# A change to a kernel

A Trainium2 kernel in raw Bass. Each change is traced through the code before it is run; then its result is given, and at the end why.

## The inputs

From the reference program:

~~~python
kernel_name = 'mk_seq_preln_d1_jaxref_r4_5a07e1'
~~~

The reference program's inputs, by name, type and shape:

~~~text
L0_attn_x: float32 [8, 1024, 256]
L0_attn_W_q: float32 [256, 256]
L0_attn_W_k: float32 [256, 256]
L0_attn_W_v: float32 [256, 256]
L0_attn_W_o: float32 [256, 256]
L0_attn_log_c: float32 []
L0_attn_beta: float32 []
L0_attn_attention_bias: float32 []
L0_ffn_kernel: bfloat16 [256, 256]
L0_ffn_input_scale: float32 [1]
L0_ffn_kernel_scale: float32 [1]
L0_ffn_bias: bfloat16 [256]
~~~

## The kernel

This version passes the check below. Parts that the changes do not touch are left out, as marked.

~~~python
import math
from contextlib import ExitStack
import concourse.bass as bass
from concourse import mybir
ALU = mybir.AluOpType
ACT = mybir.ActivationFunctionType
AX = mybir.AxisListType
F32 = mybir.dt.float32
BF16 = mybir.dt.bfloat16
I32 = mybir.dt.int32
P = 128
ACT_SET = "natural_log_exp_and_others"
EPS = 1e-5
# ... lines 14 to 17 left out
B, S, D = 8, 1024, 256
H, DH = 16, 16
HG, HPG = 4, 4
GT = 4
GTOK = GT * P
NG = B * S // GTOK
KT = S // P
RD = 18
RU = 19
HB = 32
# ... lines 28 to 30 left out
STEPS = HG * KT
N = NG * STEPS
UNIT = 4
RING = 4
# ... lines 35 to 37 left out
PROJECT_SLOTS = 35
# ... lines 39 to 68 left out
def hold(eng, passed):
    eng.sem_inc(passed, 1)
def _sb(nc, ctx, name, shape, dt=F32):
    return ctx.enter_context(nc.sbuf_tensor(name, shape, dt))
def _sem(nc, ctx, name):
    return ctx.enter_context(nc.semaphore(name))
def emit_setup(nc, g):
    with ExitStack() as ctx:
        def sb(name, shape, dt=F32):
            return _sb(nc, ctx, name, shape, dt)
# ... lines 79 to 86 left out
        w_in, s_in, k_in = (_sem(nc, ctx, n) for n in ("w_in", "s_in", "k_in"))
        consts, wt_ps, sc_ps, wt_done = (_sem(nc, ctx, n) for n in ("consts", "wt_ps", "sc_ps", "wt_done"))
        v_steps, a_steps, to_act, to_dve, g_steps = (
            _sem(nc, ctx, n) for n in ("v_steps", "a_steps", "to_act", "to_dve", "g_steps"))
        with nc.Block() as block:
# ... lines 92 to 100 left out
            def _(pool):
# ... lines 102 to 104 left out
                step.mark(pool.memset(g.sel[:, :], 0.0))
# ... lines 106 to 111 left out
                for h in range(HPG):
                    ins = pool.affine_select(out=g.sel[:, :], in_=g.sel[:, :], compare_op=ALU.not_equal, fill=1.0,
                                             base=-(HB * h + RU - 1), pattern=[[0, P]], channel_multiplier=1)
                    if h < HPG - 1:
# ... lines 116 to 119 left out
            def _(pe):
                pe.wait_ge(consts, 5)
                pe.wait_ge(s_in, 16 * 6)
                pe.matmul(g.ps[:, 0, 0:5], ones_r[:, :], srow[:, 0:5], start=True, stop=True).then_inc(sc_ps, 1)
                pe.matmul(g.ps[:, 1, 0:D], ones_rb[:, :], brow[:, :], start=True, stop=True).then_inc(sc_ps, 1)
                pe.wait_ge(w_in, 16 * 4)
                for k in range(4):
                    for oc in range(2):
                        for dc in range(2):
                            ins = pe.transpose(g.ps[:, 2 + k, dc * D + oc * P:dc * D + oc * P + P],
# ... lines 130 to 132 left out
            def _(act):
# ... lines 134 to 139 left out
                act.activation(t[:, 10:12], t[:, 8:10], ACT.Ln, bias=1.0).then_inc(to_dve, 1)
                do(2, t[:, 12:13], g.C_SP, ACT.Ln)
                act.wait_ge(to_dve, 3)
                act.activation(t[:, 13:14], t[:, 12:13], ACT.Exp, scale=0.5).then_inc(to_dve, 1)
                do(3, t[:, 16:17], t[:, 15:16], ACT.Ln, bias=1.0)
                act.activation(t[:, 17:18], t[:, 15:16], ACT.Ln, scale=-1.0, bias=1.0).then_inc(to_dve, 1)
                act.activation(g.EAB, t[:, 18:19], ACT.Exp).then_inc(to_dve, 1)
                for k in range(4):
                    act.wait_ge(wt_ps, k + 1)
                    dst = g.wT[:, :, k * D:(k + 1) * D] if k < 3 else g.woT[:, :, :]
                    act.activation(dst, g.ps[:, 2 + k, :].rearrange("p (c o) -> p c o", c=2),
                                   ACT.Copy).then_inc(wt_done, 1)
            @block.vector
            def _(v):
                step = Steps(v, v_steps, 0)
                v.wait_ge(sc_ps, 2)
                step(v.tensor_copy(t[:, 0:5], g.ps[:, 0, 0:5]))
                v.tensor_copy(g.bias_b[:, :], g.ps[:, 1, 0:D])
# ... lines 158 to 172 left out
                step(v.tensor_scalar(t[:, 14:15], g.ISQC, -EPS, None, ALU.add))
# ... lines 174 to 203 left out
def at(table, slot, half):
    return [key for key, where in table.items() if where == (slot, half) or (half, where) == (1, (slot, BOTH))]
def begun(table, slot):
    return [key for key, where in table.items() if where == (slot, BOTH)]
# ... lines 208 to 210 left out
def project_stage(nc, ctx, g, a, uses):
    def sb(name, shape, dt=F32):
        return _sb(nc, ctx, name, shape, dt)
# ... lines 214 to 216 left out
    xnT = sb("xnT", [P, 2, GTOK])
# ... lines 218 to 222 left out
    rows = sb("rows", [P, 2, GT, H, HB])
# ... lines 224 to 227 left out
    (x_in, xn_rdy, n_rdy, e_rdy, v_rdy, rows_rdy, amax_rdy, amax_r_rdy, d_steps, o_steps) = (
        _sem(nc, ctx, "pr_" + n) for n in (
# ... lines 230 to 238 left out
    def sync(sp, n, k):
        if k == 0 and n == 0:
            sp.dma_start(xt[:, :, :], g.x_g[0]).then_inc(x_in, 16)
        if k == 6 and n + 1 < NG:
            sp.wait_ge(a.b7_filled, uses.after(("X", n, 1)))
            sp.dma_start(xt[:, :, :], g.x_g[n + 1]).then_inc(x_in, 16)
        if k == 34:
            b, u = n // 2, n % 2
            toks = slice(u * GTOK, (u + 1) * GTOK)
            kts = slice(u * GT, (u + 1) * GT)
            sp.wait_ge(a.b7_copied, uses.after(("R", n, 7)))
            sp.dma_start(g.q_d[b, :, :, toks], a.q_T[:, n % 3]).then_inc(a.stored, 16)
            sp.dma_start(g.k_d[b, :, :, toks], a.k_T[:, b % 2, :, toks]).then_inc(a.stored, 16)
            sp.wait_ge(v_rdy, 2 * n + 2)
            sp.dma_start(g.v_d[b, :, kts, :], a.vals[:, b % 2, kts].rearrange("p k c r -> p k (c r)")).then_inc(
                a.stored, 16)
            sp.wait_ge(rows_rdy, 2 * n + 2)
            sp.dma_start(g.rk_d[b, :, :, kts], a.rk[:, b % 2, :, kts]).then_inc(a.stored, 16)
    def tensor(pe, n, key, part=None):
        kind, i = key
        bank = g.ps[:, 7, :]
        if part != 1:
            if uses.before((kind, n, i)):
                pe.wait_ge(a.b7_copied, uses.before((kind, n, i)))
            if kind == "X" and i == 0:
                pe.wait_ge(xn_rdy, n + 1)
            if kind == "R" and i % HG == 0:
                pe.wait_ge(rows_rdy, 2 * n + i // HG + 1)
# ... lines 267 to 269 left out
        elif kind == "M":
# ... lines 271 to 274 left out
        elif kind == "R":
            qk, hg = i // HG, i % HG
            for t in halves(part, range(GT)):
                ins = pe.transpose(bank[:, t * P:(t + 1) * P],
                                   rows[:, qk, t, hg * HPG:(hg + 1) * HPG, :].rearrange("p h r -> p (h r)"),
                                   g.ident[:, :])
        elif i == 0:
# ... lines 282 to 286 left out
        if part != 0:
            ins.then_inc(a.b7_filled, 1)
    def copy(v, n, key):
        kind, i = key
        b, u = n // 2, n % 2
        bank = g.ps[:, 7, :]
        v.wait_ge(a.b7_filled, uses.after((kind, n, i)))
        if kind == "X":
            v.tensor_copy(xnT[:, i, :], bank).then_inc(a.b7_copied, 1)
        elif kind == "M":
            t, half = i // 2, i % 2
            v.tensor_copy(qkv[:, t, 24 * half:24 * (half + 1), :].rearrange("p h d -> p (h d)"),
                          bank[:, 0:384]).then_inc(a.b7_copied, 1)
        elif kind == "R":
            qk, hg = i // HG, i % HG
            if i == 0 and n >= 3:
                v.wait_ge(a.pv_done, STEPS * (n - 2))
                v.wait_ge(a.stored, 64 * n)
            if qk == 0:
                v.tensor_copy(a.q_T[:, n % 3, hg, :], bank).then_inc(a.b7_copied, 1)
            else:
                v.tensor_copy(a.k_T[:, b % 2, hg, u * GTOK:(u + 1) * GTOK], bank).then_inc(a.b7_copied, 1)
        elif i == 0:
            v.tensor_reduce(amax_r[:, :], bank[0:2 * H, 0:P], AX.X, ALU.max).then_inc(amax_r_rdy, 1)
            v.wait_ge(amax_r_rdy, n + 1)
            v.sem_inc(a.b7_copied, 1)
        else:
# ... lines 314 to 316 left out
            v.sem_inc(a.b7_copied, 1)
# ... lines 318 to 320 left out
            for j, (uq, uk) in enumerate(pairs):
                step.mark(v.tensor_reduce(prod[:, j, 0:HG], prod[:, j, :].rearrange("p (g h) -> p g h", g=HG), AX.X,
                                          ALU.max))
            step.settle()
            for j, (uq, uk) in enumerate(pairs):
                o = ((2 * b + uq) * 2 + uk) * HG
                step.mark(v.tensor_scalar(a.opens[:, o:o + HG], prod[:, j, 0:HG], EPS, None, ALU.is_gt))
            step.settle()
            assert step.n == (4 if u == 0 else 10)
            v.sem_inc(a.open_rdy, 1)
    def scalar(act, n, k):
        if k == 19:
            act.wait_ge(n_rdy, n + 1)
            act.activation(e[:, :, :], nrm[:, :, :], ACT.Exp, scale=g.M2SC).then_inc(e_rdy, 1)
    def vector(v, n, k):
        b, u = n // 2, n % 2
        step = Steps(v, d_steps, 3 + PER * n + sum(count for slot, count in OWN.items() if slot < k))
        yqk, ssqk = y[:, :, 0:2 * H], ss[:, :, 0:2 * H]
        if k == 0:
# ... lines 340 to 346 left out
            step(v.tensor_scalar(veps[:, :], mv[:, :, 1], EPS, None, ALU.add))
# ... lines 348 to 355 left out
        if k in (9, 11, 13, 16):
            t = {9: 0, 11: 1, 13: 2, 16: 3}[k]
            v.wait_ge(a.b7_copied, uses.after(("M", n, 2 * t + 1)))
# ... lines 359 to 361 left out
            if t == GT - 1:
                step(v.tensor_scalar(ss[:, :, :], ss[:, :, :], EPS * EPS, None, ALU.max))
# ... lines 364 to 369 left out
        if k == 19:
            step(v.tensor_scalar(vg[:, :, :], y[:, :, 2 * H:], g.ZS, 1.0, ALU.mult, ALU.min))
            step(v.tensor_scalar(vg[:, :, :], vg[:, :, :], g.EAB, None, ALU.mult))
            if b >= 2:
                v.wait_ge(a.pv_done, 2 * STEPS * (b - 1))
                v.wait_ge(a.stored, 64 * n)
            for odd in range(2):
                v.tensor_tensor(a.vals[:, b % 2, u * GT:(u + 1) * GT, :, VW * odd:VW * odd + DH],
                                qkv[:, :, 2 * H + odd::2, :],
                                vg[:, :, odd::2].unsqueeze(3).broadcast_to([P, GT, H // 2, DH]),
# ... lines 380 to 394 left out
        if k == 22:
            if n >= 4:
                v.wait_ge(a.stored, 64 * n)
# ... lines 398 to 402 left out
        if k == 23:
            for qk in range(2):
                v.tensor_tensor(rows[:, qk, :, :, 0:DH], qkv[:, :, qk * H:(qk + 1) * H, :],
                                f[:, :, qk * H:(qk + 1) * H].unsqueeze(3).broadcast_to([P, GT, H, DH]),
# ... lines 407 to 412 left out
def finish_stage(nc, ctx, g, prefix, on, b7_filled, b7_copied, uses):
    def sb(name, shape, dt=F32):
        return _sb(nc, ctx, prefix + name, shape, dt)
# ... lines 416 to 418 left out
    ocT = sb("ocT", [P, 2, GTOK])
# ... lines 420 to 427 left out
    (f_in, oc_rdy, xq_rdy, yb_rdy, res_rdy, res_out, steps_v) = (_sem(nc, ctx, prefix + n) for n in (
        "in", "oc", "xq", "yb", "res", "out", "steps_v"))
    psb = g.ps[:, 7, :].bitcast(BF16)
# ... lines 431 to 440 left out
    def tensor(pe, n, key, part=None):
        kind, i = key
        bank = g.ps[:, 7, :]
        if part != 1:
            if uses.before((kind, n, i)):
                pe.wait_ge(b7_copied, uses.before((kind, n, i)))
# ... lines 447 to 454 left out
        elif kind == "W":
# ... lines 456 to 460 left out
        elif kind == "Q":
            for dc in halves(part, range(2)):
                for t in range(GT):
                    ins = pe.transpose(psb[:, dc * GTOK + t * P:dc * GTOK + (t + 1) * P],
# ... lines 465 to 471 left out
        if part != 0:
            ins.then_inc(b7_filled, 1)
    def copy(v, n, key):
        kind, i = key
        bank = g.ps[:, 7, :]
        v.wait_ge(b7_filled, uses.after((kind, n, i)))
        two = slice(2 * i, 2 * i + 2)
        if kind == "T":
            v.tensor_copy(ocT[:, i, :], bank).then_inc(b7_copied, 1)
        elif kind == "W":
# ... lines 482 to 484 left out
                    v.wait_ge(res_out, 16 * n)
            v.tensor_tensor(x1[:, two, :].rearrange("p t d -> p (t d)"),
                            xt[:, two, :].rearrange("p t d -> p (t d)"), bank, ALU.add).then_inc(b7_copied, 1)
        elif kind == "Q":
            v.tensor_copy(xqT[:, :, :], psb.rearrange("p (c n) -> p c n", c=2)).then_inc(b7_copied, 1)
        else:
            v.tensor_scalar(yb[:, two, :].rearrange("p t d -> p (t d)"), bank, g.S_OUT, None,
                            ALU.mult).then_inc(b7_copied, 1)
    def vector(v, n, k, on_rdy=None):
        step = Steps(v, steps_v, PER * n + sum(count for slot, count in OWN.items() if slot < k))
        if k == 3:
            if on_rdy is not None:
                v.wait_ge(*on_rdy)
            step(v.tensor_tensor(sq[:, :, :, :], on[:, :, :, :], on[:, :, :, :], ALU.mult))
        if k == 4:
            step(v.tensor_reduce(ss[:, :, :], sq[:, :, :, :], AX.X, ALU.add))
            step(v.tensor_scalar(ss[:, :, :], ss[:, :, :], EPS * EPS, None, ALU.max))
        if k == 6:
            root_guess(v, step, ss[:, :, :], y[:, :, :])
            newton(v, step, ss[:, :, :], y[:, :, :], y2[:, :, :], 3)
            step(v.tensor_scalar(y[:, :, :], y[:, :, :], g.ZS, 1.0, ALU.mult, ALU.min))
        if k == 8:
            v.tensor_tensor(scaled[:, :, :, :].rearrange("p t h d -> p (t h) d"),
                            on[:, :, :, :].rearrange("p t h d -> p (t h) d"),
                            y[:, :, :].rearrange("p t h -> p (t h)").unsqueeze(2).broadcast_to([P, GT * H, DH]),
                            ALU.mult).then_inc(oc_rdy, 1)
        if k == 20:
            v.wait_ge(b7_copied, uses.after(("W", n, 1)))
            for t in range(GT):
                step.mark(v.bn_stats(stats[:, t, :], x1[:, t, :]))
            step.settle()
            for t in range(GT):
                step.mark(v.bn_aggr(mv[:, t, :], stats[:, t, :]))
            step.settle()
            step(v.tensor_scalar(veps[:, :], mv[:, :, 1], EPS, None, ALU.add))
        if k == 21:
            root_guess(v, step, veps[:, :], rstd[:, :])
            newton(v, step, veps[:, :], rstd[:, :], rtmp[:, :], 3)
        if k == 22:
            for t in range(GT):
                step.mark(v.tensor_scalar(xb[:, t, :], x1[:, t, :], mv[:, t, 0:1], rstd[:, t:t + 1],
                                          ALU.subtract, ALU.mult))
            step.settle()
        if k == 23:
            step(v.tensor_scalar(vf, xb[:, :, :].rearrange("p t d -> p (t d)"), g.INV_SIN, None, ALU.mult))
            step(v.tensor_scalar(sp1.bitcast(I32), vf.bitcast(I32), 0x7F800000, None, ALU.bitwise_and))
        if k == 24:
            step(v.tensor_scalar(sp1, sp1, 2.0 ** -6, 1.5 * 2.0 ** 20, ALU.max, ALU.mult))
            step(v.tensor_tensor(sp2, vf, sp1, ALU.add))
        if k == 25:
            v.tensor_tensor(xq[:, :, :].rearrange("p t d -> p (t d)"), sp2, sp1, ALU.subtract).then_inc(xq_rdy, 1)
        if k == 27:
            step(v.tensor_reduce(rmax[:, :], xt[:, :, :], AX.X, ALU.max, apply_absolute_value=True))
            step(v.tensor_scalar(rmax[:, :], rmax[:, :], FLT_MAX / 464.001, 0.0, ALU.mult, ALU.mult))
        if k == 32:
            v.wait_ge(b7_copied, uses.after(("Y", n, 1)))
            step(v.tensor_tensor(yb[:, :, :], yb[:, :, :], g.bias_b[:, :].unsqueeze(1).broadcast_to([P, GT, D]),
                                 ALU.add))
            for t in range(GT):
                ins = v.scalar_tensor_tensor(x1[:, t, :], yb[:, t, :], rmax[:, t:t + 1], x1[:, t, :],
                                             ALU.add, ALU.add)
            ins.then_inc(res_rdy, 1)
        assert step.n == OWN.get(k, 0), (k, step.n)
    p = Shared()
    p.sync, p.tensor, p.copy, p.vector, p.stored, p.oc_rdy = sync, tensor, copy, vector, res_out, oc_rdy
    return p
def emit_layer(nc, g):
    with ExitStack() as ctx:
        def sb(name, shape, dt=F32):
            return _sb(nc, ctx, name, shape, dt)
        a = Shared()
        a.q_T = sb("q_T", [P, 3, HG, GTOK])
        a.k_T = sb("k_T", [P, 2, HG, S])
        a.vals = sb("vals", [P, 2, KT, H // 2, PW])
        a.rk = sb("rk", [P, 2, H, KT])
        a.opens = sb("opens", [1, NG * 2 * HG], I32)
        rqb = sb("rqb", [P, HPG, GTOK])
        U = sb("U", [P, RING, HPG, GTOK])
        OTs = sb("OTs", [P, GTOK])
        den = sb("den", [P, GT * HPG])
# ... lines 565 to 577 stand in the diff
            if s % KT == SUM_STEPS % KT and half == 0:
                x = HG * G + (s - SUM_STEPS) // KT
                if 0 <= x < NG * HG and G < NG:
                    found.append(("S", x // HG, x % HG))
            found += [(kind, n, i) for n, k in finished(G, s) for kind, i in at(FINISH_USES, k, half)]
            found += [(kind, n, i) for n, k in projected(G, s) for kind, i in at(PROJECT_USES, k, half)]
            return found
        def projected(G, s):
            return [(n, k) for n, k in ((G + 2, s + EARLY), (G + 3, s + EARLY - STEPS))
                    if n < NG and 0 <= k < PROJECT_SLOTS]
        def finished(G, s):
            return [(n, k) for n, k in ((G - 2, s + STEPS), (G - 1, s)) if n >= 0 and 0 <= k < FINISH_SLOTS]
        LEAD = PROJECT_LAG + PROJECT_SLOTS
        LAGS = 0, PROJECT_LAG, LEAD - EARLY
        def before_steps(k):
            return [(n, k - lag) for n, lag in enumerate(LAGS) if 0 <= k - lag < PROJECT_SLOTS]
        def use_before_steps(k, half):
            return [(kind, n, i) for n, slot in before_steps(k) for kind, i in at(PROJECT_USES, slot, half)]
        uses = Uses()
        for k in range(LEAD):
            for half in range(2):
                for key in use_before_steps(k, half):
                    uses.add(key)
        first_use = {}
        for n in range(N):
            first_use[n] = len(uses.place)
            for half in range(2):
                for key in in_step(n // STEPS, n % STEPS, half):
                    uses.add(key)
        LAST = NG - 1
        after = [(n, k) for s in range(FINISH_SLOTS) for n, k in ((LAST - 1, s + STEPS), (LAST, s))
                 if k < FINISH_SLOTS]
        tail = [(kind, n, i) for n, k in after for half in range(2) for kind, i in at(FINISH_USES, k, half)]
        tail.insert(0, ("S", LAST, HG - 1))
        for key in tail:
            uses.add(key)
        project = project_stage(nc, ctx, g, a, uses)
        finish = finish_stage(nc, ctx, g, "fi_", on, a.b7_filled, a.b7_copied, uses)
        def split(n):
            return n // STEPS, (n % STEPS) // KT, n % KT
        def banks(n):
            return (2 if n % 2 else 0), 1
        def place(n, h):
            return (h + 2) % HPG if n % 2 else h
        def chunk(n):
            return g.ps[:, 2 * (n % 2):2 * (n % 2) + 4, :].rearrange("p b n -> p (b n)")
        def opened(n):
            G, hg, kt = split(n)
            return (G * 2 + kt // UNIT) * HG + hg
        def flags_of(n):
            G, hg, kt = split(n)
            return max(G, 2 * (G // 2) + kt // UNIT) + 1
# ... lines 630 to 640 stand in the diff
                        project.sync(sp, m, k)
                for m, k in after:
                    finish.sync(sp, m, k)
                sp.wait_ge(a.stored, 64 * NG)
                sp.wait_ge(finish.stored, 16 * NG)
            @block.tensor
            def _(pe):
                def distances(n, second):
                    if n >= N:
                        return
                    G, hg, kt = split(n)
                    b, pair = G // 2, banks(n)[second]
                    if not second:
# ... lines 654 to 662 stand in the diff
                                        a.q_T[HB * h:HB * h + RD, G % 3, hg, :], start=True, stop=True)
                    if second:
                        ins.then_inc(d_rdy, 1)
                def values(n):
                    G, hg, kt = split(n)
                    b = G // 2
                    pe.wait_ge(exp_done, n + 1)
                    pe.wait_ge(project.v_rdy, 2 * (2 * b + kt // 4 + 1))
                    if kt == 0 and n >= KT:
                        pe.wait_ge(ot_done, n // KT)
                    for h in range(HPG):
                        ins = pe.matmul(g.ps[HB * h:HB * h + VW, 6, :], a.vals[:, b % 2, kt, (hg * HPG + h) // 2, DH * (h % 2):DH * (h % 2) + VW],
                                        U[:, n % RING, place(n, h), :], start=kt == 0, stop=kt == KT - 1)
                    ins.then_inc(pv_done, 1)
                def turn_sums(G, hg):
                    x = HG * G + hg
                    pe.wait_ge(a.b7_copied, uses.before(("S", G, hg)))
                    pe.wait_ge(ot_done, x + 1)
                    for t in range(GT):
                        ins = pe.transpose(g.ps[:, 7, t * P:(t + 1) * P], OTs[:, t * P:(t + 1) * P], g.ident[:, :])
                    ins.then_inc(a.b7_filled, 1)
                def use(kind, n, i, part=None):
                    if kind == "S":
                        turn_sums(n, i)
                    elif (kind, i) in FINISH_USES:
                        finish.tensor(pe, n, (kind, i), part)
                    else:
                        project.tensor(pe, n, (kind, i), part)
# ... lines 691 to 713 stand in the diff
                            use(*key)
                distances(0, 0)
                distances(0, 1)
# ... lines 717 to 724 stand in the diff
                    both = [(kind, m, i) for m, k in projected(G, s) for kind, i in begun(PROJECT_USES, k)]
                    both += [(kind, m, i) for m, k in finished(G, s) for kind, i in begun(FINISH_USES, k)]
                    for key in in_step(G, s, 0):
                        use(*key)
                    for key in both:
                        use(*key, 0)
                    unused = not in_step(G, s, 0) + in_step(G, s, 1)
                    if unused:
                        keep_busy(first_use[n])
                    if n >= 1:
                        values(n - 1)
                    for key in in_step(G, s, 1):
                        use(*key, 1 if key in both else None)
                    if unused:
                        keep_busy(first_use[n])
                values(N - 1)
                for key in tail:
                    use(*key)
                pe.wait_ge(max_steps, 4)
                pe.wait_ge(a.b7_copied, len(uses.place))
                pe.matmul(g.ps[0:1, 7, 0:1], red[:, 0:1], ones_c[:, :], start=True, stop=True).then_inc(flag_ps, 1)
            @block.scalar
            def _(act):
                act.preload_act_table_set(ACT_SET)
# ... lines 749 to 770 stand in the diff
                for k in range(LEAD):
                    for n, slot in before_steps(k):
                        project.scalar(act, n, slot)
                for n0 in range(0, N, UNIT):
                    o = opened(n0)
                    act.wait_ge(a.open_rdy, flags_of(n0))
                    hold(act, passed_act)
                    is_open = act.value_load(a.opens[0:1, o:o + 1], min_val=0, max_val=1)
                    with act.If(is_open > 0):
# ... lines 780 to 786 stand in the diff
                v.memset(a.vals[:, :, :, :, DH:VW], 0.0).then_inc(zeroed, 1)
                v.wait_ge(zeroed, 1)
                for kt in range(KT):
                    for half in range(2):
                        ones = a.vals[half * 64:half * 64 + 64, :, kt, :, DH + 2 * kt + half]
# ... lines 792 to 798 stand in the diff
                    for h in range(HPG):
                        ins = v.tensor_scalar(U[:, n % RING, place(n, h), :], rqb[:, h, :],
# ... lines 801 to 818 stand in the diff
                        v.wait_ge(a.b7_filled, uses.after(("S", (x - 1) // HG, (x - 1) % HG)))
                    v.tensor_copy(OTs[:, :], g.ps[:, 6, :]).then_inc(ot_done, 1)
                def normalise(G, hg):
                    x = HG * G + hg
                    step = Steps(v, sum_steps, 2 * x)
                    pairs = g.ps[:, 7, :].rearrange("p (a r) -> p a r", r=2 * VW)
                    sums = pairs[:, :, DH:DH + 2 * NS].rearrange("p a (b r) -> p a b r", b=2)
                    v.wait_ge(a.b7_filled, uses.after(("S", G, hg)))
                    step(v.tensor_reduce(den[:, :].rearrange("p (a b) -> p a b", b=2), sums, AX.X, ALU.add))
                    v.tensor_reduce(cm[:, x:x + 1], pairs[:, :, DH:DH + 2 * NS], AX.XY, ALU.max)
                    step(v.reciprocal(den[:, :], den[:, :]))
                    for odd in range(2):
                        v.tensor_tensor(on[:, :, hg * HPG + odd:(hg + 1) * HPG:2, :],
                                        pairs[:, :, odd * (2 * VW - DH):odd * (2 * VW - DH) + DH].rearrange(
                                            "p (t c) r -> p t c r", t=GT),
                                        den[:, odd::2].rearrange("p (t c) -> p t c", t=GT).unsqueeze(3).broadcast_to(
                                            [P, GT, HPG // 2, DH]), ALU.mult).then_inc(on_done, 1)
                    v.wait_ge(on_done, 2 * x + 2)
                    v.sem_inc(a.b7_copied, 1)
                def copy(kind, n, i):
                    if kind == "S":
                        normalise(n, i)
                    elif (kind, i) in FINISH_USES:
                        finish.copy(v, n, (kind, i))
                    else:
                        project.copy(v, n, (kind, i))
                def unit(n0, is_open):
                    for n in range(n0, n0 + UNIT):
# ... lines 847 to 852 stand in the diff
                            copy_sums(n // KT - 1)
                        for key in in_step(G, s, 1):
                            copy(*key)
                        for m, k in finished(G, s):
                            finish.vector(v, m, k)
                        for m, k in projected(G, s):
                            project.vector(v, m, k)
                for k in range(LEAD):
                    for half in range(2):
                        for key in use_before_steps(k, half):
                            copy(*key)
                    for n, slot in before_steps(k):
                        project.vector(v, n, slot)
                for n0 in range(0, N, UNIT):
                    o = opened(n0)
                    v.wait_ge(a.open_rdy, flags_of(n0))
# ... lines 869 to 880 stand in the diff
                copy_sums(NG * HG - 1)
                normalise(LAST, HG - 1)
                for m, k in after:
                    for half in range(2):
                        for kind, i in at(FINISH_USES, k, half):
                            copy(kind, m, i)
                    finish.vector(v, m, k)
                v.wait_ge(past_rdy, 1)
                v.tensor_scalar(red[:, 1:2], g.NEGB, -EXPONENT_MAX / THETA_MAX, None, ALU.is_lt).then_inc(max_steps, 1)
                v.tensor_reduce(red[:, 0:1], cm[:, :], AX.X, ALU.max).then_inc(max_steps, 1)
                v.wait_ge(max_steps, 2)
                v.tensor_scalar(red[:, 0:1], red[:, 0:1], past[:, :], None, ALU.is_gt).then_inc(max_steps, 1)
                v.wait_ge(max_steps, 3)
                v.tensor_tensor(red[:, 0:1], red[:, 0:1], red[:, 1:2], ALU.add).then_inc(max_steps, 1)
                v.wait_ge(flag_ps, 1)
                v.tensor_copy(g.flag[:, :], g.ps[0:1, 7, 0:1]).then_inc(max_steps, 1)
def emit_general(nc, g):
    with ExitStack() as ctx:
        def sb(name, shape, dt=F32):
            return _sb(nc, ctx, name, shape, dt)
        Qs, Ks = sb("Qs", [HB, P]), sb("Ks", [HB, S])
        Vs, Rs = sb("Vs", [P, KT, DH + 1]), sb("Rs", [P, KT])
        ones_s, diag = sb("ones_s", [P, P]), sb("diag", [P, KT, P])
        rqc, least, shift = sb("rqc", [P, 1]), sb("least", [P, 1]), sb("shift", [P, 1])
        X, Z, T = sb("X", [P, S]), sb("Z", [P, S]), sb("T", [P, S])
        WT = sb("WT", [P, KT, P])
        Og, rsum = sb("Og", [P, DH]), sb("rsum", [P, 1])
        gin, p_rdy, v_rdy, a_rdy, gout = (_sem(nc, ctx, "ge_" + n) for n in ("in", "p_rdy", "v_rdy", "a_rdy", "out"))
        passed_sp = _sem(nc, ctx, "ge_passed_sp")
        gv, ga, ga_ones = (_sem(nc, ctx, "ge_" + n) for n in ("v_steps", "a_steps", "ones"))
        GIN = 16 * 4
        def steps(eng, body, stored=None):
            needed = eng.value_load(g.flag[0:1, 0:1], min_val=0, max_val=2 * P)
            with eng.If(needed > 0):
                with eng.Fori(0, B) as b:
                    with eng.Fori(0, HG) as hg:
                        with eng.Fori(0, HPG // 2) as c:
                            with eng.Fori(0, 2) as odd:
                                with eng.Fori(0, KT) as t:
                                    body(b, hg, c, odd, t, (((b * HG + hg) * 2 + c) * 2 + odd) * KT + t)
                if stored is not None:
                    eng.wait_ge(stored, 16 * (B * H * KT + 1))
        with nc.Block() as block:
            @block.sync
            def _(sp):
                def body(b, hg, c, odd, t, n):
                    sp.wait_ge(gout, 16 * (n + 1))
                    hold(sp, passed_sp)
                    sp.dma_start(Qs[0:RU, :], g.q_d[bass.ds(b, 1), bass.ds((c * 2 + odd) * HB, RU), bass.ds(hg, 1),
                                                    bass.ds(t * P, P)].rearrange("a r c s -> (a r) (c s)")).then_inc(gin, 16)
                    sp.dma_start(Ks[0:RU, :], g.k_d[bass.ds(b, 1), bass.ds((c * 2 + odd) * HB, RU), bass.ds(hg, 1), :].rearrange(
                        "a r c s -> (a r) (c s)")).then_inc(gin, 16)
                    sp.dma_start(Vs[:, :, 0:DH], g.v_d[bass.ds(b, 1), :, :, bass.ds((hg * 2 + c) * PW + odd * VW, DH)].rearrange(
                        "a p k d -> (a p) k d")).then_inc(gin, 16)
                    sp.dma_start(Rs[:, :], g.rk_d[bass.ds(b, 1), :, bass.ds((hg * 2 + c) * 2 + odd, 1), :].rearrange(
                        "a p d k -> (a p) (d k)")).then_inc(gin, 16)
                    sp.wait_ge(v_rdy, 8 * n + 8)
                    hold(sp, passed_sp)
                    sp.dma_start(g.o_d[bass.ds(b, 1), bass.ds(t, 1), :, bass.ds(((hg * 2 + c) * 2 + odd) * DH, DH)].rearrange(
                        "a c p d -> (a c p) d"), Og[:, :]).then_inc(gout, 16)
                sp.sem_inc(gout, 16)
                steps(sp, body, gout)
            @block.tensor
            def _(pe):
                def body(b, hg, c, odd, t, n):
                    pe.wait_ge(gin, GIN * (n + 1))
                    pe.wait_ge(v_rdy, 8 * n + 1)
                    for half in range(2):
                        ks = slice(half * 512, (half + 1) * 512)
                        pe.matmul(g.ps[:, half, :], Qs[0:RD, :], Ks[0:RD, ks], start=True, stop=True)
                        pe.matmul(g.ps[:, 2 + half, :], ones_s[:, :],
                                  diag[:, 4 * half:4 * half + 4, :].rearrange("p k q -> p (k q)"),
                                  start=True, stop=True)
                    pe.matmul(g.ps[:, 4, 0:1], Qs[0:RU, :], g.sel[0:RU, 0:1], start=True, stop=True).then_inc(p_rdy, 1)
                    pe.wait_ge(a_rdy, 3 * n + 3)
                    for k in range(KT):
                        ins = pe.transpose(g.ps[:, 5 + k // 4, (k % 4) * P:(k % 4 + 1) * P], Z[:, k * P:(k + 1) * P],
                                           g.ident[:, :])
                    ins.then_inc(p_rdy, 1)
                    pe.wait_ge(v_rdy, 8 * n + 7)
                    for k in range(KT):
                        ins = pe.matmul(g.ps[:, 7, 0:DH + 1], WT[:, k, :], Vs[:, k, :], start=k == 0, stop=k == KT - 1)
# ... lines 963 to 965 left out
            def _(act):
                act.preload_act_table_set(ACT_SET)
                def body(b, hg, c, odd, t, n):
                    act.wait_ge(v_rdy, 8 * n + 4)
                    act.activation(T[:, :], Z[:, :], ACT.Ln).then_inc(ga, 1)
                    act.wait_ge(ga, n + 1)
                    act.activation(Z[:, :], T[:, :], ACT.Exp, scale=0.5).then_inc(a_rdy, 1)
                    act.wait_ge(v_rdy, 8 * n + 5)
                    act.activation(X[:, :], T[:, :], ACT.Ln).then_inc(a_rdy, 1)
                    act.wait_ge(v_rdy, 8 * n + 6)
                    act.wait_ge(a_rdy, 3 * n + 2)
                    act.activation(Z[:, :], X[:, :], ACT.Exp, scale=g.NEGB, bias=shift[:, :]).then_inc(a_rdy, 1)
                steps(act, body)
            @block.vector
            def _(v):
# ... lines 981 to 985 left out
                def body(b, hg, c, odd, t, n):
                    step = Steps(v, gv, 7 * n)
                    v.wait_ge(gin, GIN * (n + 1))
                    for k in range(KT):
# ... lines 990 to 992 left out
                    v.tensor_copy(rqc[:, :], g.ps[:, 4, 0:1]).then_inc(v_rdy, 1)
                    v.wait_ge(v_rdy, 8 * n + 2)
                    step(v.tensor_scalar(T[:, :], g.ps[:, 2:4, :].rearrange("p a k -> p (a k)"), rqc[:, :], 1.0 / EPS,
                                         ALU.mult, ALU.min))
                    step(v.tensor_tensor(T[:, :], T[:, :], g.ps[:, 0:2, :].rearrange("p a k -> p (a k)"), ALU.mult))
                    step(v.tensor_scalar(X[:, :], T[:, :], -2.0, 1.0, ALU.mult, ALU.add))
                    v.tensor_scalar(X[:, :], X[:, :], 1.0 + EPS, None, ALU.max).then_inc(v_rdy, 1)
# ... lines 1000 to 1007 left out
                    v.sem_inc(v_rdy, 1)
                    v.wait_ge(p_rdy, 3 * n + 2)
                    v.tensor_copy(WT[:, :, :].rearrange("p k q -> p (k q)"),
                                  g.ps[:, 5:7, :].rearrange("p a k -> p (a k)")).then_inc(v_rdy, 1)
                    v.wait_ge(p_rdy, 3 * n + 3)
                    step(v.reciprocal(rsum[:, :], g.ps[:, 7, DH:DH + 1]))
                    v.tensor_scalar(Og[:, :], g.ps[:, 7, 0:DH], rsum[:, :], None, ALU.mult).then_inc(v_rdy, 1)
                steps(v, body)
def emit_finish_again(nc, g):
    with ExitStack() as ctx:
        b7_filled, b7_copied, o_in = (_sem(nc, ctx, "rf_" + n) for n in ("filled", "copied", "o_in"))
        on = _sb(nc, ctx, "rf_on", [P, GT, H, DH])
# ... lines 1020 to 1025 left out
        finish = finish_stage(nc, ctx, g, "rf_", on, b7_filled, b7_copied, uses)
        def groups(eng, group):
            needed = eng.value_load(g.flag[0:1, 0:1], min_val=0, max_val=2 * P)
            with eng.If(needed > 0):
                for n in range(NG):
                    group(n)
                if eng is nc.sync:
                    eng.wait_ge(finish.stored, 16 * NG)
# ... lines 1034 to 1061 left out
def layer_kernel(nc, x, W_q, W_k, W_v, W_o, log_c, beta, attention_bias, ffn_w, input_scale, kernel_scale,
# ... lines 1063 to 1069 left out
    g.q_d = nc.dram_tensor("q_scratch", [B, P, HG, S], F32, kind="Internal").ap()
    g.k_d = nc.dram_tensor("k_scratch", [B, P, HG, S], F32, kind="Internal").ap()
    g.v_d = nc.dram_tensor("v_scratch", [B, P, KT, H // 2 * PW], F32, kind="Internal").ap()
    g.rk_d = nc.dram_tensor("rk_scratch", [B, P, H, KT], F32, kind="Internal").ap()
    g.o_d = nc.dram_tensor("o_scratch", [B, KT, P, D], F32, kind="Internal").ap()
    with ExitStack() as root:
        def sb(name, shape, dt=F32):
            return root.enter_context(nc.sbuf_tensor(name, shape, dt))
        g.ident = sb("ident", [P, P])
        g.ident_b = sb("ident_b", [P, P], BF16)
        g.sel = sb("sel", [P, P])
# ... lines 1081 to 1085 left out
        g.ps = root.enter_context(nc.psum_tensor("ps", [P, 8, 512], F32))
# ... lines 1087 to 1112 left out
~~~

## The check

Each version is built for the chip and then run in the instruction-level simulator with its race detector on. The run must end, and the outputs must be finite and agree with the reference within bounds. A version can fail by a data race, a semaphore race, a deadlock, NaN or inf, wrong values, a read of memory that it has not written, or a refusal by the build. The simulator fills memory that was never written with NaN and refuses most reads of bytes that still belong to an earlier tile.

## Change 1, to the kernel above

~~~diff
--- before.py
+++ after.py
@@ -565,13 +565,13 @@
         on = sb("on", [P, GT, H, DH])
         cm = sb("cm", [P, NG * HG])
         past, red, ones_c = sb("past", [P, 1]), sb("red", [P, 2]), sb("ones_c", [P, 1])
-        names = ("d_rdy", "ln_done", "exp_done", "pv_done", "ot_done", "on_done", "zeroed", "open_rdy", "b7_filled",
-                 "b7_copied", "stored", "bc_rdy", "rqb_rdy", "m_rdy", "clamped", "past_rdy", "sum_steps", "max_steps",
-                 "flag_ps")
-        (d_rdy, ln_done, exp_done, a.pv_done, ot_done, on_done, zeroed, a.open_rdy, a.b7_filled, a.b7_copied,
-         a.stored, bc_rdy, rqb_rdy, m_rdy, clamped, past_rdy, sum_steps, max_steps, flag_ps) = (
+        names = ("d_rdy", "freed", "exp_done", "pv_done", "ot_done", "on_done", "zeroed", "open_rdy", "b7_filled",
+                 "b7_copied", "stored", "m_rdy", "clamped", "past_rdy", "sum_steps", "max_steps",
+                 "flag_ps", "ln_open", "rqb_in")
+        (d_rdy, freed, exp_done, a.pv_done, ot_done, on_done, zeroed, a.open_rdy, a.b7_filled, a.b7_copied,
+         a.stored, m_rdy, clamped, past_rdy, sum_steps, max_steps, flag_ps, ln_open, rqb_in) = (
             _sem(nc, ctx, "at_" + n) for n in names)
-        passed_v, passed_pe, passed_act = (_sem(nc, ctx, "at_passed_" + n) for n in ("v", "pe", "act"))
+        passed_v, passed_act = (_sem(nc, ctx, "at_passed_" + n) for n in ("v", "act"))
         pv_done = a.pv_done
         def in_step(G, s, half):
             found = []
@@ -630,11 +630,24 @@
         with nc.Block() as block:
             @block.sync
             def _(sp):
+                def load_rq(x):
+                    G, hg = x // HG, x % HG
+                    b, u = G // 2, G % 2
+                    if hg == 0:
+                        sp.wait_ge(a.stored, 64 * (G + 1))
+                    if x:
+                        sp.wait_ge(m_rdy, KT * x)
+                    rq = g.q_d[b, RU - 1::HB, hg, u * GTOK:(u + 1) * GTOK]
+                    sp.dma_start(rqb[:, :, :], rq.unsqueeze(0).broadcast_to([P, HPG, GTOK])).then_inc(rqb_in, 16)
                 for k in range(LEAD):
                     for n, slot in before_steps(k):
                         project.sync(sp, n, slot)
+                        if (n, slot) == (0, PROJECT_SLOTS - 1):
+                            load_rq(0)
                 for n in range(N):
                     G, s = n // STEPS, n % STEPS
+                    if n % KT == UNIT and n + KT < N:
+                        load_rq(n // KT + 1)
                     for m, k in finished(G, s):
                         finish.sync(sp, m, k)
                     for m, k in projected(G, s):
@@ -654,9 +667,9 @@
                         pe.wait_ge(a.b7_copied, uses.after(("R", G, hg)))
                         pe.wait_ge(a.b7_copied, uses.after(("R", 2 * b + kt // 4, HG + hg)))
                     if second and n >= 1:
-                        pe.wait_ge(ln_done, n)
+                        pe.wait_ge(freed, n)
                     if not second and n >= 2:
-                        pe.wait_ge(ln_done, n - 1)
+                        pe.wait_ge(freed, n - 1)
                     for i in range(2):
                         h = 2 * second + i
                         ins = pe.matmul(g.ps[:, 2 * pair + i, :], a.k_T[HB * h:HB * h + RD, b % 2, hg, kt * P:(kt + 1) * P],
@@ -691,23 +704,6 @@
                 def keep_busy(used):
                     pe.wait_ge(a.b7_copied, used)
                     pe.matmul(g.ps[:, 7, 0:D], g.ident[:, :], g.woT[:, 0, :], start=True, stop=True)
-                def spread_rq(n):
-                    G, hg, kt = split(n)
-                    o, m = opened(n), HPG * (n // UNIT)
-                    pe.wait_ge(a.open_rdy, flags_of(n))
-                    hold(pe, passed_pe)
-                    is_open = pe.value_load(a.opens[0:1, o:o + 1], min_val=0, max_val=1)
-                    with pe.If(is_open > 0):
-                        pe.wait_ge(a.b7_copied, first_use[n])
-                        for h in range(HPG):
-                            if m + h:
-                                pe.wait_ge(rqb_rdy, m + h)
-                            pe.matmul(g.ps[:, 7, :], g.sel[HB * h:HB * h + RU, :], a.q_T[HB * h:HB * h + RU, G % 3, hg, :],
-                                      start=True, stop=True).then_inc(bc_rdy, 1)
-                        pe.wait_ge(rqb_rdy, m + HPG)
-                        hold(pe, passed_pe)
-                    with pe.Else():
-                        pe.sem_inc(bc_rdy, HPG)
                 for k in range(LEAD):
                     for half in range(2):
                         for key in use_before_steps(k, half):
@@ -717,8 +713,6 @@
                 distances(1, 0)
                 for n in range(N):
                     G, s = n // STEPS, n % STEPS
-                    if n % UNIT == 0:
-                        spread_rq(n)
                     if n + 1 < N:
                         distances(n + 1, 1)
                     distances(n + 2, 0)
@@ -749,22 +743,32 @@
                 def log(n, is_open):
                     if is_open:
                         act.wait_ge(clamped, n + 1)
-                        act.activation(U[:, n % RING], U[:, n % RING], ACT.Ln, scale=-2.0, bias=1.0).then_inc(ln_done, 1)
+                        act.activation(U[:, n % RING], U[:, n % RING], ACT.Ln, scale=-2.0, bias=1.0).then_inc(ln_open, 1)
                     else:
                         act.wait_ge(d_rdy, n + 1)
                         if n >= RING:
                             act.wait_ge(pv_done, n - RING + 1)
                         act.activation(U[:, n % RING].rearrange("p b n -> p (b n)"), chunk(n), ACT.Ln,
-                                       scale=-2.0 / EPS, bias=1.0).then_inc(ln_done, 1)
-                def power(n):
-                    act.wait_ge(ln_done, n + 1)
+                                       scale=-2.0 / EPS, bias=1.0).then_inc(freed, 1)
+                def power(n, *logs):
+                    for done in logs:
+                        act.wait_ge(done, n + 1)
                     act.activation(U[:, n % RING], U[:, n % RING], ACT.Exp, scale=g.NEGB).then_inc(exp_done, 1)
                 def unit(n0, is_open):
+                    if is_open:
+                        if n0:
+                            power(n0 - 1, freed, ln_open)
+                    else:
+                        act.sem_inc(ln_open, UNIT)
                     for n in range(n0, n0 + UNIT):
                         G, s = n // STEPS, n % STEPS
+                        if is_open and n > n0:
+                            power(n - 1, ln_open)
                         log(n, is_open)
-                        if n >= 1:
-                            power(n - 1)
+                        if not is_open and n > n0:
+                            power(n - 1, freed)
+                        elif not is_open and n0:
+                            power(n0 - 1, freed, ln_open)
                         for m, k in projected(G, s):
                             project.scalar(act, m, k)
                 act.activation(past[:, :], g.NEGB, ACT.Exp, scale=math.log(2.0 * U_EXACT + 1.0)).then_inc(past_rdy, 1)
@@ -780,7 +784,7 @@
                         unit(n0, True)
                     with act.Else():
                         unit(n0, False)
-                power(N - 1)
+                power(N - 1, freed, ln_open)
             @block.vector
             def _(v):
                 v.memset(ones_c[:, :], 1.0)
@@ -792,7 +796,7 @@
                         v.tensor_scalar(ones, ones, g.EAB[half * 64:half * 64 + 64], None, ALU.add).then_inc(zeroed, 1)
                 v.wait_ge(zeroed, 1 + NS)
                 project.start_vector(v)
-                def clamp(n):
+                def bound(n):
                     G, hg, kt = split(n)
                     if n >= RING:
                         v.wait_ge(pv_done, n - RING + 1)
@@ -801,18 +805,13 @@
                                               a.rk[:, (G // 2) % 2, hg * HPG + h, kt:kt + 1],
                                               1.0 / EPS, ALU.mult, ALU.min)
                     ins.then_inc(m_rdy, 1)
+                def clamp(n):
                     v.wait_ge(m_rdy, n + 1)
                     v.wait_ge(d_rdy, n + 1)
                     all4 = U[:, n % RING].rearrange("p b n -> p (b n)")
-                    v.tensor_tensor(all4, all4, chunk(n), ALU.mult).then_inc(clamped, 1)
-                def copy_rq(n):
-                    m = HPG * (n // UNIT)
-                    if n:
-                        v.wait_ge(clamped, n)
-                    for h in range(HPG):
-                        v.wait_ge(bc_rdy, m + h + 1)
-                        v.tensor_copy(rqb[:, h, :], g.ps[:, 7, :]).then_inc(rqb_rdy, 1)
-                    v.wait_ge(rqb_rdy, m + HPG)
+                    v.tensor_tensor(all4, all4, chunk(n), ALU.mult).then_inc(freed, 1)
+                    v.wait_ge(freed, n + 1)
+                    v.sem_inc(clamped, 1)
                 def copy_sums(x):
                     v.wait_ge(pv_done, KT * (x + 1))
                     if x >= 1:
@@ -847,6 +846,8 @@
                         G, s = n // STEPS, n % STEPS
                         if is_open:
                             clamp(n)
+                            if n + 1 < n0 + UNIT:
+                                bound(n + 1)
                         for key in in_step(G, s, 0):
                             copy(*key)
                         if n % KT == 0 and n >= KT:
@@ -869,12 +870,14 @@
                     hold(v, passed_v)
                     is_open = v.value_load(a.opens[0:1, o:o + 1], min_val=0, max_val=1)
                     with v.If(is_open > 0):
-                        copy_rq(n0)
+                        v.wait_ge(rqb_in, 16 * (n0 // KT + 1))
+                        if n0:
+                            v.wait_ge(m_rdy, n0)
+                        bound(n0)
                         unit(n0, True)
                     with v.Else():
                         if n0:
                             v.wait_ge(clamped, n0)
-                        v.sem_inc(rqb_rdy, HPG)
                         v.sem_inc(m_rdy, UNIT)
                         v.sem_inc(clamped, UNIT)
                         unit(n0, False)
~~~

### Trace

1. Hunks in order.
 - Names: `ln_done`, `bc_rdy`, `rqb_rdy`, `passed_pe` go; `freed`, `ln_open`, `rqb_in` come.
 - Sync: `load_rq(x)` fills `rqb` [128,4,512] from `g.q_d`, once per 8 steps.
 - Tensor, distances: `ln_done` becomes `freed`.
 - Tensor: `spread_rq` and its call are removed (bank 7, `g.sel`).
 - Scalar: `log` signals `ln_open` or `freed`; `power` takes its semaphores; `unit` reorders them.
 - Scalar tail: the last `power` waits on both.
 - Vector: `clamp` is split into `bound` and `clamp`; `copy_rq` goes.
 - Vector unit: `bound(n + 1)` follows `clamp(n)`.
 - Vector If/Else: waits on `rqb_in` and `m_rdy`; the `rqb_rdy` increment goes.

2. Names. Both tuples list 19 entries in the same order: d_rdy, freed, exp_done, and so on to ln_open, rqb_in. No printed line still uses a dropped name.

3. Contents of the load. Formerly `g.sel[HB * h:HB * h + RU, :]` times `a.q_T` spread row 32h+18, since the select has base `-(HB * h + RU - 1)`. Now `g.q_d[b, RU - 1::HB, hg, ...]` takes rows 18, 50, 82, 114: four rows of 512, broadcast over 128 partitions, giving [128,4,512]. `q_d` was stored from `a.q_T[:, n % 3]` in the same layout. For G=1, u=1, columns 512 to 1023 match `toks`. The destination's outer dim is 128 partitions, and a DMA source may repeat. Values and shape agree.

4. Is the DRAM data stored before `load_rq` reads it? Each group issues four DMAs on `a.stored`, so 64. `load_rq(0)` follows `project.sync(sp, 0, 34)` and waits 64; group 1's stores are issued later. For x=4, G=1, the wait is 128, issued at step 28 of group 0. Can group 2's stores already be counting? They come at slot 34 of group 2, which is step 34−EARLY of group 0. If EARLY exceeds 6 they precede step 28, and the vector's guard `if i == 0 and n >= 3` does not cover n=2. Then group 2's increments could help meet 128. The Trainium skill on DMA engines warns of exactly that for two in-flight DMAs sharing a semaphore. EARLY is left out; group 2 must reach slot 34 by step 31, so it is at least 3. For later groups, the R-copy wait `v.wait_ge(a.stored, 64 * n)` precedes group n's stores through `b7_copied`, so those counts are exact. This stays a possible fault at x=4 only.

5. Reuse of `rqb`. `load_rq(x)` waits `m_rdy` 8x; every `bound` of block x−1 has then finished reading. The vector waits `rqb_in` 16·(x+1) before `bound(n0)`. For n0=0 and 4 that is 16; for 8 and 12 it is 32. One load is outstanding at a time when an open block consumes it. In closed blocks `m_rdy` runs ahead, so two loads could be outstanding before a later open block; but `load_rq(x+1)` waits `m_rdy` 8(x+1), and an open unit in block x adds to `m_rdy` only after its own `rqb_in` wait. The count therefore cannot include load x+1 at that wait.

6. Can SP block the rest? At step 8x+4 it waits `m_rdy` 8x+8. In open units that comes from `bound(8x+7)`, issued after `clamp(8x+6)`. Until then SP issues nothing for steps 8x+4 to 8x+6. Project loads at slot 6 serve the next group, 26 slots later; stores at slot 34 are awaited many slots later. `finish.sync` is left out, so its load distance cannot be checked. In closed units `v.sem_inc(m_rdy, UNIT)` releases SP at the unit's start. No printed cycle appears.

7. `freed` has two producers: `chunk(n)` is released by Ln on Scalar in closed units and by the multiply on Vector in open units. Can increments overlap? Increment n+1 needs `d_rdy` n+1, whose matmuls waited `pe.wait_ge(freed, n)`. So the producers alternate in one chain. For n=3 open and n=4 closed: multiply 3 gives 4, the second distances of 4 wait 4, then Ln 4 gives 5.

8. PSUM banks. Even chunks use 0 to 3, odd ones 2 to 5. The second matmuls of n write banks 2 and 3 after `freed` n, when chunk n−1 was read; the first ones of n use 0,1 or 4,5 after n−1, when chunk n−2 was read. Removing the spread takes out bank 7 writes and their copies together; other bank 7 waits are counted by `uses`, which never included them.

9. The open path. `bound(0)` gives `m_rdy` 1; `clamp(0)` waits 1 and `d_rdy` 1, signals `freed` 1, waits for it, then raises `clamped` to 1. Only then does Ln(0) run. `bound(1)` writes slot 1. At n=3, `bound(4)` is issued by the next unit after `m_rdy` 4, with `pv_done` 1, so slot 0's Exp and values have finished. The last unit takes bound 255 under `n + 1 < n0 + UNIT`. The `unit` loop and `bound` agree, and `m_rdy` adds 1 per step.

10. Scalar order. Open: `power(n - 1, ln_open)` then Ln(n). Closed: Ln(n) then `power(n - 1, freed)`. Ln(n) needs `d_rdy` n+1, which needs `freed` n, not Exp n−1; slot reuse needs `pv_done` n−3, whose Exp came three trips before. No wait loops back. `power(N - 1, freed, ln_open)` covers both kinds at 256.

11. `ln_open` across kinds. Closed to closed: `sem_inc` of 4 runs per unit, and Exp is really held by `freed`, set by its own Ln. Closed to open: `freed` n0 covers Ln(n0−1). Open to closed: Ln(n0−1) has been issued but nothing waits for it; `act.sem_inc(ln_open, UNIT)` can run first, as the PSUM page of the Trainium skill says sequencer increments do not wait for completion. With n0=4, the count may be 3+4=7, so `ln_open` ≥ 4 passes before Ln(3) lands, and `freed` 4 came from Vector's multiply. Exp(3) could then read slot 3 unordered. By contrast Vector's Else has `v.wait_ge(clamped, n0)` before its increments. This is a real hole, met only where an open unit is followed by a closed one.

12. Does the check's data make that transition? `a.opens` is a data-dependent comparison against EPS; inputs are drawn and not shown. If all units are of one kind, steps 9 and 10 hold throughout.

13. Vector's Else: `clamped` n0 implies `m_rdy` n0, as each `clamp` waited `m_rdy` n+1; the added increments of 4 are ordered. Before an open unit, `m_rdy` n0 is awaited.

14. Weighing. Neither fault is certain: the `ln_open` hole needs an open-then-closed transition, and the `stored` count at x=4 needs an unseen EARLY above 6. Only the second would be met as a semaphore race; the first is an unordered read of slot 3. The riskiest new access is the `rqb` DMA, closed by `sp.wait_ge(m_rdy, KT * x)` and the `rqb_in` wait. With uniform units and a small EARLY the version should pass, by a narrow margin.

Verdict before the run: it passes the check (chance of passing: 54 in 100).

### Result

The version failed with a data race.

~~~text
RaceCondition: Single-core race (core 0)
WRITE(rqb) without proper synchronization with prior op WRITE(rqb) that updates at_rqb_in to 16, but this WRITE only waited on at_rqb_in >= 0. Both are SDMA packets (numbered per (queue, engine) ring, over the whole run, in the order their producers registered them): prior is packets on HWDGE queue of SP (qSPDynamicHW) engines 0,1,2,3,4,5,6,7,8,9,10,11,12,13,14,15 (#18 on engine 0); current is packets on HWDGE queue of SP (qSPDynamicHW) engines 0,1,2,3,4,5,6,7,8,9,10,11,12,13,14,15 (#24 on engine 0): same ring (engine 0), but no packet from #18 up to (not including) #24 carries DMB or WB, and  [cut]
Prior Instruction I-230 :  SP DMACopy wait:S[at_stored]>=64 out=[dt.float32@rqb_set:[[2048, 128], [512, 4], [1, 512]]] in=[dt.float32@q_scratch_set+73728:[[0, 128], [131072, 4], [1, 512]]] queue=qSPDynamicHW mode=Copy oob_is_err=True cce_op=AluOpType.bypass single_packet=False ant_dge_precooked=True  update:S[at_rqb_in]+=16
Current Instruction I-241 :  SP DMACopy wait:S[at_m_rdy]>=8 out=[dt.float32@rqb_set:[[2048, 128], [512, 4], [1, 512]]] in=[dt.float32@q_scratch_set+74752:[[0, 128], [131072, 4], [1, 512]]] queue=qSPDynamicHW mode=Copy oob_is_err=True cce_op=AluOpType.bypass single_packet=False ant_dge_precooked=True  update:S[at_rqb_in]+=16
~~~

## Trying a fix

The prior write of `rqb` is I-230, `load_rq(0)`, which takes `at_rqb_in` to 16; the current one is I-241, `load_rq(1)`, which waits only for `at_m_rdy` 8. The message is cut after the ring remark. An Else unit adds 4 to `m_rdy` without waiting for `rqb_in`, so two closed units make 8 with load 0 still in flight; one ring does not order the writes. After two closed units `sp.wait_ge(m_rdy, KT * x)` orders readers only. SP is also to await 16 * x before load x, and all 64 loads at the end. Waiting in Vector's Else would tie closed units to an unused load. One related count slip is mended: `act.sem_inc(ln_open, UNIT)` may pass an unfinished Ln (step 11); group 2's stores are ordered too, in case EARLY exceeds 6 (step 4).

~~~diff
--- before.py
+++ after.py
@@ -248,4 +248,6 @@
             kts = slice(u * GT, (u + 1) * GT)
             sp.wait_ge(a.b7_copied, uses.after(("R", n, 7)))
+            if n:
+                sp.wait_ge(a.stored, 64 * n)
             sp.dma_start(g.q_d[b, :, :, toks], a.q_T[:, n % 3]).then_inc(a.stored, 16)
             sp.dma_start(g.k_d[b, :, :, toks], a.k_T[:, b % 2, :, toks]).then_inc(a.stored, 16)
@@ -638,4 +640,5 @@
                     if x:
                         sp.wait_ge(m_rdy, KT * x)
+                        sp.wait_ge(rqb_in, 16 * x)
                     rq = g.q_d[b, RU - 1::HB, hg, u * GTOK:(u + 1) * GTOK]
                     sp.dma_start(rqb[:, :, :], rq.unsqueeze(0).broadcast_to([P, HPG, GTOK])).then_inc(rqb_in, 16)
@@ -656,4 +659,5 @@
                     finish.sync(sp, m, k)
                 sp.wait_ge(a.stored, 64 * NG)
+                sp.wait_ge(rqb_in, 16 * NG * HG)
                 sp.wait_ge(finish.stored, 16 * NG)
             @block.tensor
@@ -760,4 +764,6 @@
                             power(n0 - 1, freed, ln_open)
                     else:
+                        if n0:
+                            act.wait_ge(ln_open, n0)
                         act.sem_inc(ln_open, UNIT)
                     for n in range(n0, n0 + UNIT):
~~~

Load x now starts only after load x-1 has landed, and the last one lands before the block ends: 64 loads give 1024, the final count. The new waits name only DMAs, Ln instructions or `sem_inc` increments issued earlier on the same queue, so they close no cycle by themselves. The remaining risk is a fault behind the first: SP held at `m_rdy` while an open unit needs a load from the left-out `finish.sync`, or a race on a left-out line. A pass is more likely than not. Chance of passing: 70 in 100.

The patched version passed the check.

The run confirms that the patched version passes the check; it was not run on a chip. `sp.wait_ge(rqb_in, 16 * x)` cures the fault, and the change keeps its prefetch. The final wait, the `ln_open` wait and the `stored` wait were not tested alone. The last guesses at EARLY; of its groups only n = 2 can need it, since n = 1 has no such conflict and from n = 3 the R copy already waits. It makes SP wait for group 0's stores before group 1's, which `load_rq(0)` already does.

## Why change 1 failed

The rule is that of the Trainium skill's DMA page: two DMAs on one queue and engine are not ordered in their writes, and only a wait on the full completion count orders them.

Before the change `rqb` was written by `v.tensor_copy`, on the engine that also read it and only in the open branch, the four copies of a unit followed by one `rqb_rdy` wait.

On a chip the older rows could land last and be read by an open unit of a later block. If no such unit follows, nobody reads them, and load 0 may have long landed by then. Harm for these inputs is not run.

The trace in hindsight. Step 5 went wrong. It noted that "two loads could be outstanding before a later open block", then closed this by showing that the `rqb_in` count could not be met early. The pair of writes to the same `rqb` was never tested. Step 6 even stated that closed units release SP "at the unit's start". Step 14 then named `sp.wait_ge(m_rdy, KT * x)` and the `rqb_in` wait as closing the access; the first does not, and the second stands only in the open branch. Step 14 also expected uniform units to pass given a small EARLY, yet units that are all closed meet exactly this fault.

Steps 9 and 10 miscount: NG = 16 and STEPS = 32 give N = 512, so the last bound is 511 and the last count 512, not 255 and 256.

Step 11's `ln_open` hole follows from the code; the patched version closes it by waiting for `ln_open` n0 before it adds 4. Step 4's suspicion at x=4 depends on an EARLY that is left out. The patched version orders those stores, but no run shows that it had to.

To carry over. When a DMA prefetch into a single buffer replaces a copy made only on one branch, trace the branch that never consumes it: a count raised by a bare increment there does not show that the previous load has landed, so the next load must be ordered after the previous load's completion, for example by a wait of its own on the full completion count or through an engine that made that wait.
